# A change to a kernel

A Trainium2 kernel in raw Bass. Each change is traced through the code before it is run; then its result is given, and at the end why.

## The inputs

From the reference program:

~~~python
kernel_name = 'mk_flamingo_gated_d2_seqx_r4_f7d096'
~~~

The reference program's inputs, by name, type and shape:

~~~text
x: float32 [1, 2048, 256]
ctx_2048: float32 [1, 1601, 512]
mask_BxS2_if0: int32 [1, 1601]
mask_BxS2_ik0: int32 [1, 1601]
g_xattn: float32 [2]
g_ffn: float32 [2]
L0_xattn_W_in: float32 [256, 256]
L0_xattn_b_in: float32 [256]
L0_xattn_g_res: float32 [256]
L0_xattn_g_init: float32 [512]
L0_ffn_router_w: float32 [256, 8]
L0_ffn_router_b: float32 [8]
L0_ffn_w1: float32 [8, 256, 2048]
L0_ffn_w2: float32 [8, 1024, 256]
L1_xattn_b: float32 [1]
L1_ffn_rw1: float32 [256, 1024]
L1_ffn_rb1: float32 [1024]
L1_ffn_rw2: float32 [1024, 8]
L1_ffn_rb2: float32 [8]
L1_ffn_w1: float32 [8, 256, 1024]
L1_ffn_b1: float32 [8, 1024]
L1_ffn_w2: float32 [8, 1024, 256]
L1_ffn_b2: float32 [8, 256]
~~~

## The kernel

This version passes the check below. Parts that the changes do not touch are left out, as marked.

~~~python
from contextlib import ExitStack
import numpy as np
import concourse.bass as bass
from concourse import mybir
F32 = mybir.dt.float32
F32R = mybir.dt.float32r
I32 = mybir.dt.int32
U32 = mybir.dt.uint32
BF16 = mybir.dt.bfloat16
ALU = mybir.AluOpType
ACT = mybir.ActivationFunctionType
AX = mybir.AxisListType
P = 128
D = 256
T = 2048
NC = T // P
S2 = 1601
NK = 13
REM = S2 - 12 * P
E = 8
# ... lines 21 to 31 left out
def constants():
# ... lines 33 to 42 left out
    seg = np.ones((E, 32), np.float32)
# ... lines 44 to 54 left out
class Chain:
    def __init__(self, sem):
        self.sem, self.n = sem, 0
    def step(self, e, made):
        self.n += 1
        made.then_inc(self.sem, 1)
        e.wait_ge(self.sem, self.n)
def build(nc, cst, x, ctx_2048, plen, kmask, g_xattn, g_ffn, W_in, b_in, g_res, g_init, rw0, rb0, w01, w02,
          att_b, rw1, rb1, rw2, rb2, w11, w12, b12, out):
    es = ExitStack()
    with es:
        def sb(name, shape, dt=F32):
            return es.enter_context(nc.sbuf_tensor(name, shape, dt))[:, :]
        def sem(name):
            return es.enter_context(nc.semaphore(name))
        X = sb("X", [P, NC * D]).rearrange("p (c d) -> p c d", d=D)
        WS = [sb(f"WS{i}", [P, 6144]) for i in range(2)]
        KS = sb("KS", [P, E * NK * P], F32R).rearrange("p (h k) -> p h k", h=E)
        V = sb("V", [P, NK * D]).rearrange("p (c d) -> p c d", d=D)
        Z0 = sb("Z0", [P, 4096])
        Z1 = sb("Z1", [P, 4096])
        QS = [sb(f"QS{i}", [P, 2048], F32R).rearrange("p (h q) -> p h q", h=4) for i in range(2)]
        AK = [sb(f"AK{i}", [P, 1024], F32R).rearrange("p (h c) -> p h c", h=8) for i in range(2)]
        AU = [sb(f"AU{i}", [P, 512], F32R).rearrange("p (h c) -> p h c", h=4) for i in range(2)]
        MBH = sb("MBH", [P, 2 * NK], F32R)
        CT = sb("CT", [P, C_N])
# ... lines 81 to 84 left out
        PB = [PQ[:, 512 * i:512 * i + 512] for i in range(4)]
# ... lines 86 to 95 left out
        ident, ones = CT[:, C_ID:C_ID + P], CT[:, C_ONE:C_ONE + P]
        gates, tg, attb, gres = sm(4), sm(4), sm(1), sm(2)
        rw0s, rb0s, rb1s, rw2s, rb2s = sm(16), sm(8), sm(8), sm(64), sm(8)
        ssk, ssv, rs, mb = sm(NK), sm(NK), sm(NK), sm(NK)
        st6, mv, rst, rst2, nh = sm(NC * 6), sm(NC * 2), sm(NC), sm(NC), sm(16)
        flag = sm(4)
# ... lines 102 to 111 left out
        LOH = Z0[:, 2304:2304 + NK * P].rearrange("p (j q) -> p j q", q=P)
        iota128 = CT[:, C_I128:C_I128 + P]
        Win = Z0[:, 0:512].rearrange("p (k n) -> p k n", k=2)
        gIB, bIB = Z0[:, 512:768], Z0[:, 768:1024]
        U3 = [Z0[:, 1024 + 256 * i:1280 + 256 * i] for i in range(3)]
        DR = [Z0[:, 1792 + 256 * i:2048 + 256 * i] for i in range(2)]
        zero = WS[1][:, 3072:5120]
        HIN = [WS[1][:, 256 * i:256 * i + 256] for i in range(4)]
        HT = [WS[1][:, 1024 + 256 * i:1280 + 256 * i] for i in range(4)]
        DG = [WS[1][:, 2048 + 256 * i:2304 + 256 * i] for i in range(4)]
        XN, XT = HIN, HT
        FXL = [Z0[:, 256 * i:256 * i + 256] for i in range(2)]
        FXT = [Z0[:, 512 + 256 * i:768 + 256 * i] for i in range(2)]
        FS = [Z0[:, 1024 + 512 * i:1536 + 512 * i] for i in range(4)]
        FY = [Z0[:, 3072 + 256 * i:3328 + 256 * i] for i in range(2)]
        FB = [Z0[:, 3584 + 256 * i:3840 + 256 * i] for i in range(2)]
        GR = [Z1[:, 256 * i:256 * i + 256] for i in range(8)]
        RW1 = Z0[:, 0:2048].rearrange("p (k n) -> p k n", k=2)
# ... lines 130 to 140 stand in the diff
        LT = Z0[0:8, 2048:2560]
        mean = mv.rearrange("p (c s) -> p c s", s=2)[:, :, 0]
        var = mv.rearrange("p (c s) -> p c s", s=2)[:, :, 1]
        d_plen, d_x, d_cst, d_ctx, d_small = (sem(n) for n in ("d_plen", "d_x", "d_cst", "d_ctx", "d_small"))
        d_clear = [sem("d_clear0"), sem("d_clear1")]
        d_dep = [sem(f"d_dep{i}") for i in range(2)]
        d_dg = [sem(f"d_dg{i}") for i in range(4)]
        d_sc = [[sem(f"d_sc{l}{i}") for i in range(4)] for l in range(2)]
        d_up = [[sem(f"d_up{l}{i}") for i in range(2)] for l in range(2)]
        d_down = [[sem(f"d_down{l}{i}") for i in range(2)] for l in range(2)]
        d_bias = [sem(f"d_bias{i}") for i in range(2)]
        d_xl = [[sem(f"d_xl{l}{i}") for i in range(2)] for l in range(2)]
        d_y = [[sem(f"d_y{l}{i}") for i in range(2)] for l in range(2)]
        d_gr = [[sem(f"d_gr{l}{i}") for i in range(8)] for l in range(2)]
        d_rw1, d_out = sem("d_rw1"), sem("d_out")
        v_pad, p_set, a_tg = sem("v_pad"), sem("p_set"), sem("a_tg")
        v_len, t_plg, v_loh, v_hst, v_cn, v_plug = (sem(n) for n in ("v_len", "t_plg", "v_loh", "v_hst", "v_cn", "v_plug"))
        a_ss, v_pw, p_pw = sem("a_ss"), sem("v_pw"), sem("p_pw")
        v_u, t_dep, v_dep, v_win = sem("v_u"), sem("t_dep"), sem("v_dep"), sem("v_win")
        v_hin, t_hin, a_ht, t_h, v_x1 = sem("v_hin"), sem("t_hin"), sem("a_ht"), sem("t_h"), sem("v_x1")
        v_xn, t_xn, a_xt, t_lg = sem("v_xn"), sem("t_xn"), sem("a_xt"), sem("t_lg")
        v_la, a_ex, v_oh, t_rank, v_pos, v_eid, v_xs = (
            [sem(f"{n}{l}") for l in range(2)] for n in ("v_la", "a_ex", "v_oh", "t_rank", "v_pos", "v_eid", "v_xs"))
        v_flag, t_flag, v_mbh, v_ka, t_ka = (sem(n) for n in ("v_flag", "t_flag", "v_mbh", "v_ka", "t_ka"))
# ... lines 165 to 174 stand in the diff
        vc = Chain(sem("v_own"))
        pc = Chain(sem("p_own"))
# ... lines 177 to 215 stand in the diff
            def turned(ring, key, ins, done):
                b = ring["banks"][ring["n"] % len(ring["banks"])]
                ring["n"] += 1
                bank_of[key] = b
                if ring["free"].get(b):
                    e.wait_ge(*ring["free"][b])
                ring["free"][b] = done
                for i, v in enumerate(ins):
                    t = e.transpose(PB[b][:, i * P:i * P + P], v, ident)
                return t
# ... lines 226 to 228 left out
            e.matmul(PB[1][:, 0:NK], ones, lenf, start=True, stop=True)
            e.matmul(PB[2][:, 0:1], ones[0:1, :], lenf[0:1, 0:1], start=True, stop=True).then_inc(t_plg, 1)
# ... lines 231 to 236 left out
            e.matmul(PB[1][:, 0:NC], ones, hst, start=True, stop=True).then_inc(t_plg, 1)
            for c in range(NK):
                bank = PB[6 + c % 2][:, 0:D]
# ... lines 240 to 242 left out
                t = e.matmul(bank, CT[:, C_L:C_L + P], U3[c % 3], start=True, stop=c == 0)
                if c:
                    t = e.matmul(bank, CT[:, C_L2:C_L2 + P], U3[(c - 1) % 3], start=False, stop=True)
# ... lines 246 to 282 left out
            def ranks(l):
# ... lines 284 to 286 left out
                e.matmul(PB[5][:, 0:n], ones, OH[:, 0:n], start=True, stop=True).then_inc(t_rank[l], 1)
            ranks(0)
            e.wait_ge(v_flag, 1)
            e.matmul(PB[4][0:1, 0:P], flag[:, 0:1], ident, start=True, stop=True).then_inc(t_flag, 1)
            e.wait_ge(v_flag, 2)
            e.matmul(PB[4][:, 0:1], CT[0:1, C_ONE:C_ONE + P], flag[0:1, 1:2], start=True, stop=True).then_inc(t_flag, 1)
            def experts(l, nt, ring, extra):
                up_n = 2 * FF if l == 0 else FF
                def turn_x(i):
                    e.wait_ge(d_xl[l][i % 2], landed(i, 2))
                    turned(ring, ("x", l, i), [FXL[i % 2][:, k * P:k * P + P] for k in range(2)],
                           (a_tr[l], ring["n"] + 1)).then_inc(t_tr[l], 1)
                    bank_of["xt", l, i] = ring["n"]
                def up(c):
                    i, n = divmod(c, 2)
                    w = WS[i % 2][:, 0:2 * up_n].rearrange("p (k n) -> p k n", k=2)
                    if n == 0:
                        e.wait_ge(a_tr[l], bank_of["xt", l, i])
# ... lines 305 to 309 left out
                    for part in range(2 - l):
                        bank = PB[2 * (c % 2) + part] if l == 0 else PB[c % 4]
                        for j in range(4):
                            o = part * FF + (4 * n + j) * P
                            for k in range(2):
                                t = e.matmul(bank[:, j * P:j * P + P], w[:, k, o:o + P], FXT[i % 2][:, k * P:k * P + P],
                                             start=k == 0, stop=k == 1)
                        t.then_inc(t_up[l], 1)
                def down(c):
                    i, n = divmod(c, 2)
                    w = WS[i % 2][:, 4096:6144].rearrange("p (c n) -> p c n", c=8)
# ... lines 321 to 339 left out
            ring0 = {"banks": (4, 5), "n": 0, "free": {4: (v_flag, 3), 5: (v_flag, 3)}}
            def keys(c):
                if c % 2 == 0 and 1 <= c // 2 <= NK:
                    k = c // 2 - 1
                    e.wait_ge(v_ka, k + 1)
                    for f in range(2):
                        t = turned(ring0, ("k", k, f), [AK[k % 2][:, 4 * f + h, :].bitcast(F32) for h in range(4)],
                                   (a_tr[0], ring0["n"] + 1))
                        t.then_inc(t_tr[0], 1)
# ... lines 349 to 426 stand in the diff
                if f == 0 and g:
                    e.wait_ge(v_lt, g)
                e.matmul(PB[6][0:8, :], rw2s[:, 8 * f:8 * f + 8], HR[m % 2], start=f == 0, stop=f == 7).then_inc(t_lm, 1)
            for g in range(4):
                for t4 in range(4):
                    c = 4 * g + t4
                    e.wait_ge(v_xr, c + 1)
                    turned(ring, ("xr", c), [XR[c % 4][:, k * P:k * P + P] for k in range(2)],
                           (v_xg, c + 1)).then_inc(t_xr, 1)
                for f in range(9):
                    if f < 8:
# ... lines 438 to 440 left out
                        if m == 0:
                            e.wait_ge(d_rw1, 16)
                            e.wait_ge(a_p, 416)
                            e.wait_ge(v_rec, 8)
                            e.wait_ge(a_ot, 8)
# ... lines 446 to 454 left out
                for t4 in range(4):
                    c = 4 * g + t4
                    t = e.transpose(PB[7][:, c * E:c * E + E], LT[:, t4 * P:t4 * P + P], ident[0:8, 0:8])
# ... lines 458 to 460 left out
            ring1 = {"banks": (4, 5), "n": 0, "free": {}}
            experts(1, NT1, ring1, lambda c: None)
        @block.vector
        def _(e):
            def stats(c):
                vc.step(e, e.bn_stats(st6[:, 6 * c:6 * c + 6], X[:, c, :]))
                e.bn_aggr(mv[:, 2 * c:2 * c + 2], st6[:, 6 * c:6 * c + 6]).then_inc(vc.sem, 1)
                vc.n += 1
            def inv_std(a=0, b=NC):
                e.wait_ge(vc.sem, vc.n)
                e.tensor_scalar(rst[:, a:b], var[:, a:b], EPS, None, ALU.add).then_inc(v_pw, 1)
            e.memset(CK[:, 12, :], 0.0).then_inc(v_pad, 1)
            e.memset(V[:, 12, :], 0.0).then_inc(v_pad, 1)
# ... lines 474 to 478 left out
            vc.step(e, e.tensor_tensor_scan(hi, ones[:, 0:NK], PB[1][:, 0:NK], 0.0, ALU.mult, ALU.add))
            vc.step(e, e.tensor_tensor(hi, hi, PB[1][:, 0:NK], ALU.subtract))
            vc.step(e, e.tensor_tensor(vv, hi, PB[0][:, 0:NK], ALU.add))
            vc.step(e, e.tensor_single_scalar(hi, lenf, 0.0, ALU.is_equal))
            vc.step(e, e.scalar_tensor_tensor(vv, hi, 4.0e6, vv, ALU.mult, ALU.add))
            vc.step(e, e.tensor_scalar(poi, vv, -1.0, None, ALU.add))
            vc.step(e, e.tensor_single_scalar(poh, poi, 7, ALU.arith_shift_right))
            vc.step(e, e.tensor_copy(hi, poh))
            vc.step(e, e.scalar_tensor_tensor(lo, hi, -float(P), vv, ALU.mult, ALU.add))
            vc.step(e, e.tensor_scalar(lo, lo, -1.0, None, ALU.add))
            e.tensor_tensor(hoh, hi.unsqueeze(2).broadcast_to([P, NK, NC]),
                            iota128[:, 0:NC].unsqueeze(1).broadcast_to([P, NK, NC]), ALU.is_equal)
            e.tensor_tensor(LOH, lo.unsqueeze(2).broadcast_to([P, NK, P]),
                            iota128.unsqueeze(1).broadcast_to([P, NK, P]), ALU.is_equal).then_inc(v_loh, 1)
# ... lines 493 to 496 left out
            vc.step(e, e.tensor_tensor_scan(cn, ones[:, 0:NC], PB[1][:, 0:NC], 0.0, ALU.mult, ALU.add))
            vc.step(e, e.tensor_tensor(cn, cn, PB[1][:, 0:NC], ALU.subtract))
            vc.step(e, e.tensor_tensor(cn, cn, PB[0][:, 0:NC], ALU.add))
            vc.step(e, e.tensor_single_scalar(wrp[:, 0:1], PB[2][:, 0:1], 0.0, ALU.is_equal))
            vc.step(e, e.tensor_single_scalar(wrp[:, 1:2], hst[:, 15:16], 0.0, ALU.is_equal))
            vc.step(e, e.tensor_tensor(wrp[:, 2:3], wrp[:, 0:1], wrp[:, 1:2], ALU.mult))
            e.scalar_tensor_tensor(cn[:, 15:16], CT[:, C_LAST:C_LAST + 1], wrp[:, 2:3], cn[:, 15:16],
                                   ALU.mult, ALU.add).then_inc(v_cn, 1)
            e.wait_ge(v_cn, 1)
            vc.step(e, e.tensor_scalar(tt, cn, 1.0, float(S2 - 1), ALU.subtract, ALU.min))
# ... lines 507 to 510 left out
            vc.step(e, e.tensor_tensor(rs, ssk, ssv, ALU.add))
            e.tensor_scalar(rs, rs, 1.0 / (2 * D), EPS, ALU.mult, ALU.add).then_inc(v_pw, 1)
            e.wait_ge(p_pw, 1)
            vc.step(e, e.tensor_scalar(rs, rs, float(np.float32(np.exp(-0.001))), None, ALU.mult))
            def evac_dep(c):
# ... lines 516 to 518 left out
                e.tensor_tensor(DR[c % 2], PB[6 + c % 2][:, 0:D], bIB, ALU.add).then_inc(v_dep, 1)
            e.wait_ge(d_small, 192)
            for c in range(NK):
                if c >= 3:
                    e.wait_ge(t_dep, c - 1)
                e.scalar_tensor_tensor(U3[c % 3], CK[:, c, :], rs[:, c:c + 1], gIB, ALU.mult, ALU.mult).then_inc(v_u, 1)
# ... lines 525 to 534 left out
            e.tensor_scalar(rst2, rst2, EPS, None, ALU.add).then_inc(v_pw, 1)
            e.wait_ge(p_pw, 3)
            vc.step(e, e.tensor_tensor(rst2, rst2, rst, ALU.mult))
            for k in range(2):
                e.tensor_scalar(Win[:, k, :], Win[:, k, :], gres[:, k:k + 1], None, ALU.mult).then_inc(v_win, 1)
            for c in range(NC + 2):
                if c < NC:
                    if c >= 4:
                        e.wait_ge(t_hin, c - 3)
                    e.tensor_scalar(HIN[c % 4], X[:, c, :], mean[:, c:c + 1], rst2[:, c:c + 1], ALU.subtract,
                                    ALU.mult).then_inc(v_hin, 1)
                b = c - 2
                if 0 <= b < NC:
# ... lines 548 to 552 left out
                    e.scalar_tensor_tensor(X[:, b, :], DG[b % 4], tg[:, 0:1], X[:, b, :], ALU.mult,
                                           ALU.add).then_inc(v_x1, 1)
                    e.wait_ge(v_x1, b + 1)
                    stats(b)
            def route(l, rb, nt, logits):
# ... lines 558 to 572 left out
                if picks == 1:
                    e.tensor_tensor(a3, l3, m1.unsqueeze(2).broadcast_to([P, NC, E]), ALU.subtract).then_inc(v_la[l], 1)
# ... lines 575 to 577 left out
                else:
                    vc.step(e, e.scalar_tensor_tensor(l3, oh[:, 0:NC, :], -3.0e38, l3, ALU.mult, ALU.add))
                    pick(1, m2)
                    e.tensor_tensor(tt, m2, m1, ALU.subtract).then_inc(v_la[l], 1)
# ... lines 582 to 585 left out
                e.tensor_scalar(pr[:, 0:cc], pr[:, 0:cc], tg[:, 2 + l:3 + l], None, ALU.mult).then_inc(v_oh[l], 1)
# ... lines 587 to 595 left out
                vc.step(e, e.tensor_tensor_scan(bi, ones[:, 0:E], nti, 0.0, ALU.mult, ALU.add))
                vc.step(e, e.tensor_tensor(bas, bi, nti, ALU.subtract))
                vc.step(e, e.tensor_scalar(bas, bas, float(P), None, ALU.mult))
                r3 = rk[:, 0:n].rearrange("p (e c) -> p e c", e=E)
                vc.step(e, e.tensor_tensor(r3, r3, bas.unsqueeze(2).broadcast_to([P, E, cc]), ALU.add))
                vc.step(e, e.tensor_tensor(rk[:, 0:n], rk[:, 0:n], OH[:, 0:n], ALU.mult))
                vc.step(e, e.tensor_reduce(pos[:, 0:cc], rk[:, 0:n].rearrange("p (e c) -> p c e", e=E), AX.X, ALU.add))
                e.tensor_copy(posi[:, 0:cc], pos[:, 0:cc]).then_inc(v_pos[l], 1)
                b7 = sc7[:, 0:nt * 7].rearrange("p (t e) -> p t e", e=7)
                vc.step(e, e.tensor_tensor(b7, CT[:, C_IOT:C_IOT + nt].unsqueeze(2).broadcast_to([P, nt, 7]),
                                           bi[:, 0:7].unsqueeze(1).broadcast_to([P, nt, 7]), ALU.is_ge))
                vc.step(e, e.tensor_reduce(mxx[:, 0:nt], b7, AX.X, ALU.add))
# ... lines 608 to 610 left out
            for c in range(NC):
                if c >= 4:
                    e.wait_ge(t_xn, c - 3)
                e.tensor_scalar(XN[c % 4], X[:, c, :], mean[:, c:c + 1], rst[:, c:c + 1], ALU.subtract,
                                ALU.mult).then_inc(v_xn, 1)
# ... lines 616 to 618 left out
            for c in range(NC):
                if c >= 4:
                    e.wait_ge(d_sc[0][c % 4], landed(c - 4, 4))
                e.tensor_scalar(XN[c % 4], X[:, c, :], mean[:, c:c + 1], rst[:, c:c + 1], ALU.subtract,
                                ALU.mult).then_inc(v_xs[0], 1)
            vc.step(e, e.tensor_scalar(mb[:, 0:NK], mski, -MASKED, MASKED, ALU.mult, ALU.add))
            vc.step(e, e.tensor_scalar(mb[:, 0:NK], mb[:, 0:NK], attb[:, 0:1], None, ALU.add))
            vc.step(e, e.tensor_tensor(mb[:, 12:13], mb[:, 12:13], CT[:, C_PAD:C_PAD + 1], ALU.add))
            vc.step(e, e.tensor_copy(MBH[:, 0:NK], mb))
            vc.step(e, e.tensor_tensor(MBH[:, NK:2 * NK], mb, MBH[:, 0:NK].bitcast(F32), ALU.subtract))
            vc.step(e, e.tensor_copy(ssk, mski))
            e.tensor_reduce(flag[:, 0:1], ssk, AX.X, ALU.max).then_inc(v_flag, 1)
            e.wait_ge(t_flag, 1)
            e.tensor_reduce(flag[0:1, 1:2], PB[4][0:1, 0:P], AX.X, ALU.max).then_inc(v_flag, 1)
            e.wait_ge(t_flag, 2)
            e.tensor_scalar(flag[:, 2:3], PB[4][:, 0:1], 32.0 ** -0.5, None, ALU.mult).then_inc(v_flag, 1)
            e.wait_ge(v_flag, 3)
            def experts(l, nt, extra):
                def gated(c):
# ... lines 638 to 640 left out
                    e.tensor_tensor(h, h, PB[2 * (c % 2) + 1], ALU.mult).then_inc(v_h, 1)
                def out_row(i):
# ... lines 643 to 648 left out
                    else:
                        e.wait_ge(d_bias[i % 2], landed(i, 2))
                        e.tensor_tensor(FY[i % 2], y, FB[i % 2], ALU.add).then_inc(v_y[l], 1)
# ... lines 652 to 657 left out
            def keys(c):
                if c % 2 == 1 and c // 2 < NK:
                    k = c // 2
                    a = AK[k % 2]
                    k3 = CK[:, k, :].rearrange("p (h d) -> p h d", h=E)
                    if k == 0:
                        e.wait_ge(p_set, 16)
                    if k >= 2:
                        e.wait_ge(t_tr[0], bank_of["kt", k - 2, 1])
                    e.tensor_copy(a[:, :, 0:32], k3).then_inc(vc.sem, 1)
                    vc.n += 1
                    e.tensor_copy(a[:, :, 32:64], k3)
                    for j, o in ((0, 96), (1, 98)):
                        e.tensor_copy(a[:, :, o:o + 1], MBH[:, j * NK + k:j * NK + k + 1].bitcast(F32)
                                      .unsqueeze(1).broadcast_to([P, E, 1]))
                    e.wait_ge(vc.sem, vc.n)
                    e.tensor_tensor(a[:, :, 64:96], k3, a[:, :, 0:32].bitcast(F32), ALU.subtract).then_inc(v_ka, 1)
            experts(0, NT0, keys)
            def added(g):
                for c in range(4 * g, 4 * g + 4):
                    e.wait_ge(d_gr[0][c % 8], landed(c, 8))
                    e.scalar_tensor_tensor(X[:, c, :], GR[c % 8], pr[:, c:c + 1], X[:, c, :], ALU.mult,
                                           ALU.add).then_inc(v_x2, 1)
# ... lines 681 to 756 stand in the diff
            query_norms(0, 4)
            for i, _ in enumerate(maxima(0)):
                if i in (8, 20, 32):
                    added((i + 4) // 12)
# ... lines 761 to 770 stand in the diff
            for g in range(4):
                for t4 in range(4):
                    c = 4 * g + t4
                    if c >= 4:
                        e.wait_ge(t_xr, c - 3)
                    e.tensor_scalar(XR[c % 4], X[:, c, :], mean[:, c:c + 1], rst[:, c:c + 1], ALU.subtract,
                                    ALU.mult).then_inc(v_xr, 1)
                    e.wait_ge(t_xr, c + 1)
                    if g >= 2:
                        e.wait_ge(t_hr, 8 * (g - 2) + 8)
                    e.tensor_copy(XG[g % 2][:, :, t4 * P:t4 * P + P],
                                  PB[bank_of["xr", c]][:, 0:D].rearrange("p (k q) -> p k q", k=2)).then_inc(v_xg, 1)
# ... lines 783 to 789 left out
            for c in range(NC):
                if c >= 4:
                    e.wait_ge(d_sc[1][c % 4], 2 * landed(c - 4, 4))
                e.tensor_scalar(XR[c % 4], X[:, c, :], mean[:, c:c + 1], rst[:, c:c + 1], ALU.subtract,
                                ALU.mult).then_inc(v_xs[1], 1)
            experts(1, NT1, lambda c: None)
            for c in range(NC):
                for k in range(2):
                    s = (2 * c + k) % 8
                    e.wait_ge(d_gr[1][s], landed(c, 4))
                    e.scalar_tensor_tensor(X[:, c, :], GR[s], pr[:, k * NC + c:k * NC + c + 1], X[:, c, :], ALU.mult,
                                           ALU.add).then_inc(v_x4, 1)
                    e.wait_ge(v_x4, 2 * c + k + 1)
        @block.scalar
        def _(e):
# ... lines 805 to 808 left out
            e.dma_start(V[:, 0:12, :], ctx_2048[0:12 * P, D:2 * D].rearrange("(c p) d -> p c d", p=P)).then_inc(d_ctx, 16)
            e.dma_start(V[0:REM, 12, :], ctx_2048[12 * P:S2, D:2 * D]).then_inc(d_ctx, 16)
            e.dma_start(mski, kmask).then_inc(d_ctx, 16)
            e.wait_ge(d_small, 192)
            e.wait_ge(p_set, 1)
# ... lines 814 to 818 left out
            e.activation(tg, gates, ACT.Tanh).then_inc(a_tg, 1)
            e.wait_ge(d_ctx, 80)
            for c in range(NK):
                e.activation(PB[4][:, 0:D], CK[:, c, :], ACT.Square, accum_out=ssk[:, c:c + 1]).then_inc(a_ss, 1)
                e.activation(PB[5][:, 0:D], V[:, c, :], ACT.Square, accum_out=ssv[:, c:c + 1]).then_inc(a_ss, 1)
# ... lines 824 to 835 left out
            e.activation(la, la, ACT.Exp).then_inc(a_ex[0], 1)
            def experts(l, nt, extra):
                def turn_x(i):
                    e.wait_ge(t_tr[l], bank_of["xt", l, i])
                    if i >= 2:
                        e.wait_ge(t_up[l], (2 - l) * 2 * (i - 1))
                    e.activation(FXT[i % 2], PB[bank_of["x", l, i]][:, 0:D], ACT.Copy).then_inc(a_tr[l], 1)
                def gated(c):
                    i, n = divmod(c, 2)
# ... lines 845 to 849 left out
                    else:
                        for j in range(4):
                            o = 2 * FF + 4 * n + j
                            t = e.activation(FS[c % 4][:, j * P:j * P + P], PB[c % 4][:, j * P:j * P + P], ACT.Silu,
                                             bias=WS[i % 2][:, o:o + 1])
# ... lines 855 to 862 left out
            def keys(c):
                if c % 2 == 0 and 1 <= c // 2 <= NK:
                    k = c // 2 - 1
                    for f in range(2):
                        e.wait_ge(t_tr[0], bank_of["kt", k, f])
                        e.activation(KS[:, 4 * f:4 * f + 4, k * P:k * P + P],
                                     PB[bank_of["k", k, f]].rearrange("p (h k) -> p h k", h=4),
                                     ACT.Copy).then_inc(a_tr[0], 1)
            experts(0, NT0, keys)
            def maxima(n):
                q = QS[n % 2]
                def turn_q(t4):
                    j = 4 * n + t4
                    e.wait_ge(t_q, j + 1)
                    if n >= 2 and t4 == 0:
                        e.wait_ge(t_s, 52 * (n - 1))
                    e.activation(q[:, :, t4 * P:t4 * P + P], PB[bank_of["q", j]].rearrange("p (h k) -> p h k", h=4),
                                 ACT.Copy).then_inc(a_q, 1)
# ... lines 881 to 923 stand in the diff
                if m >= 2:
                    e.wait_ge(t_lm, m - 1)
                e.activation(HR[m % 2], PB[m % 3], ACT.Silu, bias=rb1s[:, f:f + 1]).then_inc(a_hr, 1)
            e.wait_ge(v_la[1], 1)
            e.activation(tt, tt, ACT.Exp).then_inc(a_ex[1], 1)
            experts(1, NT1, lambda c: None)
        @block.gpsimd
        def _(e):
            e.memset(zero, 0.0).then_inc(p_set, 1)
            e.memset(nh, -0.5).then_inc(p_set, 1)
            for t in AK + AU:
                e.memset(t[:, :, 96:128].bitcast(F32), 0.0).then_inc(p_set, 1)
            for t in AU:
                e.memset(t[:, :, 0:96].bitcast(F32), 0.0).then_inc(p_set, 1)
            e.wait_ge(p_set, 8)
            for t in AU:
# ... lines 940 to 947 stand in the diff
            power(rs, 1)
            power(rst, 2)
            power(rst2, 3)
            e.wait_ge(v_plug, 1)
            e.wait_ge(d_dep[0], landed(NK - 1, 2))
            e.wait_ge(d_dep[1], landed(NK - 2, 2))
            for c in range(NC):
                if c >= 4:
                    e.wait_ge(v_x1, c - 3)
                e.indirect_dma_start(DG[c % 4], None, dep_d, bass.IndirectOffsetOnAxis(
                    ap=plugi[:, c:c + 1].bitcast(U32), axis=0)).then_inc(d_dg[c % 4], 16)
            power(rst, 4)
# ... lines 960 to 963 left out
                e.indirect_dma_start(xs0, bass.IndirectOffsetOnAxis(ap=posi[:, c:c + 1].bitcast(U32), axis=0),
                                     XN[c % 4], None).then_inc(d_sc[0][c % 4], 16)
            def fetched(g):
                for c in range(4 * g, 4 * g + 4):
                    if c >= 8:
                        e.wait_ge(v_x2, c - 7)
                    e.indirect_dma_start(GR[c % 8], None, ys0, bass.IndirectOffsetOnAxis(
                        ap=posi[:, c:c + 1].bitcast(U32), axis=0)).then_inc(d_gr[0][c % 8], 16)
# ... lines 972 to 1000 stand in the diff
            for c in range(NC):
                e.wait_ge(v_xs[1], c + 1)
                for k in range(2):
                    j = k * NC + c
                    e.indirect_dma_start(xs1, bass.IndirectOffsetOnAxis(ap=posi[:, j:j + 1].bitcast(U32), axis=0),
                                         XR[c % 4], None).then_inc(d_sc[1][c % 4], 16)
            e.wait_ge(d_y[1][0], landed(NT1 - 1, 2))
            e.wait_ge(d_y[1][1], landed(NT1 - 2, 2))
# ... lines 1009 to 1017 left out
        def _(e):
            e.dma_start(leni, plen).then_inc(d_plen, 16)
            for c in range(0, NC, 4):
                e.dma_start(X[:, c:c + 4, :], x[c * P:(c + 4) * P, :].rearrange("(c p) d -> p c d", p=P)).then_inc(d_x, 16)
# ... lines 1022 to 1036 left out
            def experts(l, nt, xs, ys, w_up, w_down):
                up_n = 4 * FF if l == 0 else 2 * FF + 8
                regs = {}
                def load_up(i):
# ... lines 1041 to 1045 left out
                    e.dma_start(WS[i % 2][:, 0:up_n], w_up[bass.ds(regs[i] * P, P), :]).then_inc(d_up[l][i % 2], 16)
                def load_down(i):
                    if i >= 2:
                        e.wait_ge(t_down[l], 2 * (i - 2) + 2)
                    e.dma_start(WS[i % 2][:, 4096:6144], w_down[bass.ds(regs[i] * P, P), :]).then_inc(d_down[l][i % 2], 16)
# ... lines 1051 to 1055 left out
                def load_x(i):
                    if i >= 2:
                        e.wait_ge(t_tr[l], bank_of["xt", l, i - 2])
# ... lines 1059 to 1088 left out
            for c in range(NC):
                e.wait_ge(v_x4, 2 * c + 2)
                e.dma_start(out[c * P:(c + 1) * P, :], X[:, c, :]).then_inc(d_out, 16)
# ... lines 1092 to 1142 left out
~~~

## The check

Each version is built for the chip and then run in the instruction-level simulator with its race detector on. The run must end, and the outputs must be finite and agree with the reference within bounds. A version can fail by a data race, a semaphore race, a deadlock, NaN or inf, wrong values, a read of memory that it has not written, or a refusal by the build. The simulator fills memory that was never written with NaN and refuses most reads of bytes that still belong to an earlier tile.

## Change 1, to the kernel above

~~~diff
--- before.py
+++ after.py
@@ -130,11 +130,11 @@
         QT = [Z0[:, 2048 + 128 * i:2176 + 128 * i] for i in range(2)]
         REC, OT = Z0[:, 2304:2816], Z0[:, 2816:3328]
         MP = [Z0[:, 3328 + 16 * i:3344 + 16 * i] for i in range(2)]
-        MX, NM = Z0[:, 3360:3364], Z0[:, 3364:3368]
-        RT = Z0[:, 3368:3384]
+        MX = Z0[:, 3360:3364]
         PT = [Z1[:, 512 * i:512 * i + 512] for i in range(8)]
+        PT += [WS[0][:, 2048 + 512 * i:2560 + 512 * i] for i in range(8)]
         ACC = [WS[i][:, 0:2048] for i in range(2)]
-        PIECE = NK * P // 4
+        PIECE = 402
         XR = [Z1[:, 256 * i:256 * i + 256] for i in range(4)]
         XG = [Z1[:, 1024 + 1024 * i:2048 + 1024 * i].rearrange("p (k q) -> p k q", k=2) for i in range(2)]
         HR = [Z1[:, 3072 + 512 * i:3584 + 512 * i] for i in range(2)]
@@ -165,10 +165,10 @@
         t_tr, a_tr, t_up, t_down, v_y = (
             [sem(f"{n}{l}") for l in range(2)] for n in ("t_tr", "a_tr", "t_up", "t_down", "v_y"))
         a_silu, v_h, a_h = sem("a_silu"), sem("v_h"), sem("a_h")
-        v_x2, v_q, t_q, a_q, t_pc, v_pc, v_nm, t_m, a_m = (
-            sem(n) for n in ("v_x2", "v_q", "t_q", "a_q", "t_pc", "v_pc", "v_nm", "t_m", "a_m"))
-        t_s, a_p, p_acc, t_v, v_rec, a_ot, t_rec, v_rt, t_ot, v_ot, v_x3 = (
-            sem(n) for n in ("t_s", "a_p", "p_acc", "t_v", "v_rec", "a_ot", "t_rec", "v_rt", "t_ot", "v_ot", "v_x3"))
+        v_x2, v_qn, p_q, t_q, a_q, t_pc, v_pc, v_m, t_m, a_m = (
+            sem(n) for n in ("v_x2", "v_qn", "p_q", "t_q", "a_q", "t_pc", "v_pc", "v_m", "t_m", "a_m"))
+        t_s, a_p, p_acc, t_v, v_rec, a_ot, v_ot, t_ot, v_x3 = (
+            sem(n) for n in ("t_s", "a_p", "p_acc", "t_v", "v_rec", "a_ot", "v_ot", "t_ot", "v_x3"))
         t_xr, v_xr, v_xg, t_hr, a_hr, t_lm, v_lt, t_lt = (
             sem(n) for n in ("t_xr", "v_xr", "v_xg", "t_hr", "a_hr", "t_lm", "v_lt", "t_lt"))
         v_x4 = sem("v_x4")
@@ -177,39 +177,39 @@
         bank_of = {}
         def landed(i, slots):
             return 16 * (i // slots + 1)
-        def val6(n, kc):
-            return 80 * n + 4 * kc + 4 * (kc // 2)
         def val_done(n, kc, hh):
-            return val6(n, kc) + hh + (5 if kc % 2 else 1)
+            before = 80 * n + 4 * kc + 4 * max(0, (kc - 1) // 2)
+            return before + hh + (5 if kc and kc % 2 == 0 else 1)
         def acc_done(n, kc, hh):
-            return 28 * n + 4 * (kc // 2) + hh + 1
-        def interleaved(maxima, scores, values, attended, into_x, last_stats):
-            late = []
+            return 24 * n + 4 * (max(kc, 1) // 2) + hh + 1
+        def on_pool(kc):
+            return kc == 0 or kc % 2 == 1
+        def interleaved(maxima, scores, values, attended, turned_out, into_x):
             side = iter(())
             for step in range(8 * NK + 1):
                 n, kc = divmod(step, NK)
                 if kc == 0:
-                    for _ in side:
-                        pass
                     side = maxima(n + 1) if n < 7 else iter(())
-                for half in range(2):
-                    if n < 8:
-                        scores(n, kc, 2 * half)
-                        scores(n, kc, 2 * half + 1)
+                    next(side, None)
+                left = (5, 5, 6)[kc % 3] if kc < NK - 1 else 0
+                if n < 8:
+                    for hh in range(4):
+                        scores(n, kc, hh)
+                        if kc:
+                            next(side, None)
+                        if kc == 3 and hh == 1 and n:
+                            into_x(n - 1)
+                    for _ in range(left - (4 if kc else 0)):
                         next(side, None)
-                    if step:
-                        m, j = divmod(step - 1, NK)
-                        values(m, j, 6 + half)
-                        next(side, None)
-                        next(side, None)
-                if step and j == NK - 1:
-                    attended(m)
-                    late.append(m)
-                if kc == 3 and late:
-                    into_x(late.pop())
-                    if n == 7:
-                        last_stats()
-            into_x(late.pop())
+                if step:
+                    m, j = divmod(step - 1, NK)
+                    values(m, j)
+                    if j == NK - 1:
+                        attended(m)
+                if kc == 2 and n and n < 8:
+                    turned_out(n - 1)
+            turned_out(7)
+            into_x(7)
         block = es.enter_context(nc.Block())
         @block.tensor
         def _(e):
@@ -349,78 +349,76 @@
                         bank_of["kt", k, f] = ring0["n"]
             experts(0, NT0, ring0, keys)
             ring = {"banks": (4, 5, 3), "n": 0, "free": dict(ring0["free"])}
-            count = {"s": 0}
             def maxima(n):
                 hf = n % 2
                 q = QS[n % 2]
                 def turn_q(t4):
                     j = 4 * n + t4
-                    e.wait_ge(v_q, j + 1)
+                    e.wait_ge(p_q, j + 1)
                     turned(ring, ("q", j), [AK[j % 2][:, h, :].bitcast(F32) for h in range(4)],
                            (a_q, j + 1)).then_inc(t_q, 1)
                 def turn_m(t4):
                     j = 4 * n + t4
-                    e.wait_ge(v_nm, j + 1)
+                    e.wait_ge(v_m, j + 1)
                     turned(ring, ("m", j), [AU[j % 2][:, h, :].bitcast(F32) for h in range(4)],
                            (a_m, j + 1)).then_inc(t_m, 1)
+                turn_q(0)
                 yield
-                turn_q(0)
                 for t4 in range(4):
                     e.wait_ge(a_q, 4 * n + t4 + 1)
-                    for h in range(4):
-                        for s in range(4):
-                            r = 16 * (4 * n + t4) + 4 * h + s
-                            b = ring["banks"][ring["n"] % 3]
-                            ring["n"] += 1
-                            bank_of["pc", r] = b
-                            if ring["free"].get(b):
-                                e.wait_ge(*ring["free"][b])
-                            ring["free"][b] = (v_pc, r + 1)
-                            e.matmul(PB[b][:, 0:PIECE], q[:, h, t4 * P:t4 * P + P],
-                                     KS[:, 4 * hf + h, s * PIECE:(s + 1) * PIECE], start=True,
-                                     stop=True).then_inc(t_pc, 1)
-                            if 4 * h + s == 4 and t4:
-                                turn_m(t4 - 1)
-                            if 4 * h + s == 13 and t4 < 3:
-                                turn_q(t4 + 1)
-                            yield
-                yield
-                yield
+                    for i in range(16):
+                        h, s = divmod(i, 4)
+                        r = 16 * (4 * n + t4) + i
+                        b = ring["banks"][ring["n"] % 3]
+                        ring["n"] += 1
+                        bank_of["pc", r] = b
+                        if ring["free"].get(b):
+                            e.wait_ge(*ring["free"][b])
+                        ring["free"][b] = (v_pc, r + 1)
+                        e.matmul(PB[b][:, 0:PIECE], q[:, h, t4 * P:t4 * P + P],
+                                 KS[:, 4 * hf + h, s * PIECE:(s + 1) * PIECE], start=True,
+                                 stop=True).then_inc(t_pc, 1)
+                        if i == 6 and t4 < 3:
+                            turn_q(t4 + 1)
+                        if i == 8 and t4:
+                            turn_m(t4 - 1)
+                        yield
                 turn_m(3)
-                yield
             def scores(n, kc, hh):
-                g = count["s"]
-                count["s"] += 1
+                g = 52 * n + 4 * kc + hh
                 if kc == 0 and hh == 0:
                     e.wait_ge(a_m, 4 * n + 4)
                 if g >= 3:
                     e.wait_ge(a_p, g - 2)
                 e.matmul(PB[g % 3], KS[:, 4 * (n % 2) + hh, kc * P:kc * P + P], QS[n % 2][:, hh, :],
                          start=True, stop=True).then_inc(t_s, 1)
-            def values(n, kc, bank):
+            def summed(n, kc, start, stop, src):
+                for hh in range(4):
+                    e.matmul(PB[7][32 * hh:32 * hh + 32, :], ones[:, 0:32], src(hh), start=start, stop=stop,
+                             tile_position=(0, 32 * hh)).then_inc(t_v, 1)
+            def values(n, kc):
                 hf = n % 2
-                e.wait_ge(a_p, 52 * n + 4 * kc + 4)
+                g = 52 * n + 4 * kc
+                e.wait_ge(a_p, g + 4)
                 if kc == 0 and n:
-                    e.wait_ge(v_rec, n)
                     e.wait_ge(a_ot, n)
-                if bank == 7 and kc % 2 == 0 and kc < NK - 1:
-                    return
                 for hh in range(4):
-                    src = PT[(52 * n + 4 * kc + hh) % 8]
-                    if bank == 7 and kc == NK - 1:
-                        e.wait_ge(p_acc, acc_done(n, kc, hh))
-                        src = ACC[n % 2][:, 512 * hh:512 * hh + 512]
-                    lhs = V[:, kc, (4 * hf + hh) * 32:(4 * hf + hh) * 32 + 32] if bank == 6 else ones[:, 0:32]
-                    e.matmul(PB[bank][32 * hh:32 * hh + 32, :], lhs, src, start=kc == bank - 6, stop=kc == NK - 1,
+                    e.matmul(PB[6][32 * hh:32 * hh + 32, :], V[:, kc, (4 * hf + hh) * 32:(4 * hf + hh) * 32 + 32],
+                             PT[(g + hh) % 16], start=kc == 0, stop=kc == NK - 1,
                              tile_position=(0, 32 * hh)).then_inc(t_v, 1)
-            def into_x(n):
-                e.wait_ge(v_rec, n + 1)
-                turned(ring, ("r", n), [REC[:, j * P:j * P + P] for j in range(4)], (v_rt, n + 1)).then_inc(t_rec, 1)
-                e.wait_ge(a_ot, n + 1)
-                turned(ring, ("o", n), [OT[:, j * P:j * P + P] for j in range(4)], (v_ot, n + 1)).then_inc(t_ot, 1)
+                if not on_pool(kc):
+                    if kc == 2 and n:
+                        e.wait_ge(v_rec, n)
+                    summed(n, kc, kc == 2, False, lambda hh: PT[(g + hh) % 16])
+                if kc == NK - 1:
+                    e.wait_ge(p_acc, acc_done(n, NK - 2, 3))
+                    summed(n, kc, False, True, lambda hh: ACC[n % 2][:, 512 * hh:512 * hh + 512])
+            def turned_out(n):
+                e.wait_ge(v_ot, n + 1)
+                turned(ring, ("o", n), [OT[:, j * P:j * P + P] for j in range(4)], (v_x3, n + 1)).then_inc(t_ot, 1)
             for _ in maxima(0):
                 pass
-            interleaved(maxima, scores, values, lambda n: None, into_x, lambda: None)
+            interleaved(maxima, scores, values, lambda n: None, turned_out, lambda n: None)
             def lm(g, f):
                 m = 8 * g + f
                 e.wait_ge(a_hr, m + 1)
@@ -681,76 +679,47 @@
                     e.wait_ge(v_x2, c + 1)
                     stats(c)
             def query_norms(a, b):
-                vc.step(e, e.tensor_scalar(rst2[:, a:b], rst[:, a:b], flag[:, 2:3], None, ALU.mult))
-            def queries(n, t4):
-                qg, hf = divmod(n, 2)
-                c = 4 * qg + t4
-                j = 4 * n + t4
-                a, qt = AK[j % 2], QT[j % 2]
-                q3 = qt.rearrange("p (h d) -> p h d", h=4)
-                if j >= 2:
-                    e.wait_ge(t_q, j - 1)
-                else:
-                    e.wait_ge(t_tr[0], bank_of["kt", NK - 1, 1])
-                vc.step(e, e.tensor_scalar(qt, X[:, c, hf * P:hf * P + P], mean[:, c:c + 1], rst2[:, c:c + 1],
-                                           ALU.subtract, ALU.mult))
-                if j < 2:
-                    for o, v in ((96, 1.0), (97, 0.0), (98, 1.0), (99, 0.0)):
-                        e.memset(a[:, 0:4, o:o + 1].bitcast(F32), v)
-                e.tensor_copy(a[:, 0:4, 0:32], q3).then_inc(vc.sem, 1)
-                vc.n += 1
-                e.tensor_copy(a[:, 0:4, 64:96], q3)
-                e.wait_ge(vc.sem, vc.n)
-                e.tensor_tensor(a[:, 0:4, 32:64], q3, a[:, 0:4, 0:32].bitcast(F32), ALU.subtract).then_inc(v_q, 1)
-            def negated(j):
+                e.tensor_scalar(rst2[:, a:b], rst[:, a:b], flag[:, 2:3], None, ALU.mult).then_inc(v_qn, 1)
+            def split(j):
                 au = AU[j % 2]
+                mp = MP[j % 2].rearrange("p (h s) -> p h s", s=4)
                 e.wait_ge(v_pc, 16 * j + 16)
                 if j >= 2:
                     e.wait_ge(t_m, j - 1)
-                vc.step(e, e.tensor_reduce(MX, MP[j % 2].rearrange("p (h s) -> p h s", s=4), AX.X, ALU.max))
-                vc.step(e, e.tensor_scalar(NM, MX, -1.0, None, ALU.mult))
-                vc.step(e, e.tensor_copy(au[:, :, 97:98], NM.unsqueeze(2)))
-                e.tensor_tensor(au[:, :, 99:100], NM.unsqueeze(2), au[:, :, 97:98].bitcast(F32),
-                                ALU.subtract).then_inc(v_nm, 1)
+                e.tensor_reduce(MX, mp, AX.X, ALU.max)
+                vc.step(e, e.tensor_reduce(au[:, :, 97:98], mp, AX.X, ALU.max))
+                e.tensor_tensor(au[:, :, 99:100], MX.unsqueeze(2), au[:, :, 97:98].bitcast(F32),
+                                ALU.subtract).then_inc(v_m, 1)
             def maxima(n):
-                queries(n, 0)
                 yield
                 for t4 in range(4):
                     j = 4 * n + t4
                     for i in range(16):
                         r = 16 * j + i
                         e.wait_ge(t_pc, r + 1)
+                        if i == 0 and j >= 2:
+                            e.wait_ge(v_m, j - 1)
                         e.tensor_reduce(MP[j % 2][:, i:i + 1], PB[bank_of["pc", r]][:, 0:PIECE], AX.X,
                                         ALU.max).then_inc(v_pc, 1)
-                        if i == 8 and t4 < 3:
-                            queries(n, t4 + 1)
+                        if i == 15:
+                            split(j)
                         yield
-                    negated(j)
-                yield
-                yield
-                yield
             def attended(n):
                 e.wait_ge(t_v, 80 * n + 80)
-                if n:
-                    e.wait_ge(t_rec, n)
-                e.tensor_copy(REC, PB[7]).then_inc(v_rec, 1)
+                e.reciprocal(REC, PB[7]).then_inc(v_rec, 1)
+                e.wait_ge(v_rec, n + 1)
+                e.wait_ge(a_ot, n + 1)
+                e.tensor_tensor(OT, OT, REC, ALU.mult).then_inc(v_ot, 1)
             def into_x(n):
                 qg, hf = divmod(n, 2)
-                e.wait_ge(t_rec, n + 1)
-                e.reciprocal(RT, PB[bank_of["r", n]].rearrange("p (g d) -> p g d", d=32)[:, :, 0]).then_inc(v_rt, 1)
                 e.wait_ge(t_ot, n + 1)
-                e.wait_ge(v_rt, n + 1)
-                e.tensor_tensor(OT.rearrange("p (g d) -> p g d", d=32),
-                                PB[bank_of["o", n]].rearrange("p (g d) -> p g d", d=32),
-                                RT.unsqueeze(2).broadcast_to([P, 16, 32]), ALU.mult).then_inc(v_ot, 1)
-                e.wait_ge(v_ot, n + 1)
                 v = X[:, 4 * qg:4 * qg + 4, hf * P:hf * P + P]
-                e.scalar_tensor_tensor(v, OT.rearrange("p (c d) -> p c d", c=4), tg[:, 1:2], v, ALU.mult,
+                e.scalar_tensor_tensor(v, PB[bank_of["o", n]].rearrange("p (c d) -> p c d", c=4), tg[:, 1:2], v, ALU.mult,
                                        ALU.add).then_inc(v_x3, 1)
-            def last_stats():
-                e.wait_ge(v_x3, 6)
-                for c in range(NC - 4):
-                    stats(c)
+                if hf:
+                    e.wait_ge(v_x3, n + 1)
+                    for c in range(4 * qg, 4 * qg + 4):
+                        stats(c)
             added(0)
             inv_std(0, 4)
             e.wait_ge(p_pw, 5)
@@ -761,10 +730,7 @@
             inv_std(4, NC)
             e.wait_ge(p_pw, 6)
             query_norms(4, NC)
-            interleaved(maxima, lambda *a: None, lambda *a: None, attended, into_x, last_stats)
-            e.wait_ge(v_x3, 8)
-            for c in range(NC - 4, NC):
-                stats(c)
+            interleaved(maxima, lambda *a: None, lambda *a: None, attended, lambda n: None, into_x)
             inv_std()
             e.wait_ge(p_pw, 7)
             e.wait_ge(t_v, 640)
@@ -881,43 +847,39 @@
                 def turn_m(t4):
                     j = 4 * n + t4
                     e.wait_ge(t_m, j + 1)
-                    e.wait_ge(v_pc, 16 * j + 16)
                     e.activation(q[96:128, :, t4 * P:t4 * P + P],
                                  PB[bank_of["m", j]][96:128, :].rearrange("p (h k) -> p h k", h=4),
                                  ACT.Copy).then_inc(a_m, 1)
+                turn_q(0)
                 yield
-                turn_q(0)
                 for t4 in range(4):
                     for i in range(16):
-                        if i == 4 and t4:
+                        if i == 6 and t4 < 3:
+                            turn_q(t4 + 1)
+                        if i == 8 and t4:
                             turn_m(t4 - 1)
-                        if i == 13 and t4 < 3:
-                            turn_q(t4 + 1)
                         yield
-                yield
-                yield
                 turn_m(3)
-                yield
             def scores(n, kc, hh):
                 g = 52 * n + 4 * kc + hh
                 e.wait_ge(t_s, g + 1)
-                if g >= 8:
-                    m, rest = divmod(g - 8, 52)
+                if g >= 16:
+                    m, rest = divmod(g - 16, 52)
                     k, h = divmod(rest, 4)
                     e.wait_ge(t_v, val_done(m, k, h))
-                    if k % 2 == 0:
+                    if on_pool(k):
                         e.wait_ge(p_acc, acc_done(m, k, h))
                 else:
                     e.wait_ge(v_x2, NC)
-                e.activation(PT[g % 8], PB[g % 3], ACT.Exp).then_inc(a_p, 1)
+                e.activation(PT[g % 16], PB[g % 3], ACT.Exp).then_inc(a_p, 1)
             def attended(n):
                 e.wait_ge(t_v, 80 * n + 80)
                 if n:
-                    e.wait_ge(v_x3, n)
+                    e.wait_ge(t_ot, n)
                 e.activation(OT, PB[6], ACT.Copy).then_inc(a_ot, 1)
             for _ in maxima(0):
                 pass
-            interleaved(maxima, scores, lambda *a: None, attended, lambda n: None, lambda: None)
+            interleaved(maxima, scores, lambda *a: None, attended, lambda n: None, lambda n: None)
             for m in range(32):
                 f = m % 8
                 e.wait_ge(t_hr, m + 1)
@@ -940,8 +902,8 @@
                 e.memset(t[:, :, 96:97].bitcast(F32), 1.0).then_inc(p_set, 1)
                 e.memset(t[:, :, 98:99].bitcast(F32), 1.0).then_inc(p_set, 1)
             for t in AK:
-                e.memset(t[:, :, 97:98].bitcast(F32), 1.0).then_inc(p_set, 1)
-                e.memset(t[:, :, 99:100].bitcast(F32), 1.0).then_inc(p_set, 1)
+                e.memset(t[:, :, 97:98].bitcast(F32), -1.0).then_inc(p_set, 1)
+                e.memset(t[:, :, 99:100].bitcast(F32), -1.0).then_inc(p_set, 1)
             def power(v, n):
                 e.wait_ge(v_pw, n)
                 e.tensor_tensor(v, v, nh[:, 0:v.shape[1]], ALU.pow).then_inc(p_pw, 1)
@@ -972,29 +934,59 @@
             e.wait_ge(d_y[0][0], landed(NT0 - 1, 2))
             e.wait_ge(d_y[0][1], landed(NT0 - 2, 2))
             e.wait_ge(v_y[0], NT0)
+            def queries(j):
+                n, t4 = divmod(j, 4)
+                qg, hf = divmod(n, 2)
+                c = 4 * qg + t4
+                a, qt = AK[j % 2], QT[j % 2]
+                q3 = qt.rearrange("p (h d) -> p h d", h=4)
+                e.wait_ge(v_qn, 2 if qg else 1)
+                if j < 2:
+                    e.wait_ge(t_tr[0], bank_of["kt", NK - 1, 1])
+                    for o, v in ((96, 1.0), (97, 0.0), (98, 1.0), (99, 0.0)):
+                        e.memset(a[:, 0:4, o:o + 1].bitcast(F32), v)
+                else:
+                    e.wait_ge(t_q, j - 1)
+                pc.step(e, e.tensor_scalar(qt, X[:, c, hf * P:hf * P + P], mean[:, c:c + 1], rst2[:, c:c + 1],
+                                           ALU.subtract, ALU.mult))
+                e.tensor_copy(a[:, 0:4, 64:96], q3)
+                pc.step(e, e.tensor_copy(a[:, 0:4, 0:32], q3))
+                e.tensor_tensor(a[:, 0:4, 32:64], q3, a[:, 0:4, 0:32].bitcast(F32), ALU.subtract).then_inc(p_q, 1)
             fetched(0)
             fetched(1)
             power(rst[:, 0:4], 5)
+            queries(0)
+            queries(1)
             fetched(2)
             fetched(3)
+            queries(2)
+            queries(3)
             power(rst[:, 4:NC], 6)
+            queries(4)
+            queries(5)
+            def maxima(n):
+                yield
+                for t4 in range(4):
+                    for i in range(16):
+                        if i == 2 and t4 == 0:
+                            queries(4 * n + 2)
+                        if i == 6 and t4 < 3 and 4 * n + t4 + 3 < 32:
+                            queries(4 * n + t4 + 3)
+                        yield
             def scores(n, kc, hh):
-                if kc % 2:
+                if not on_pool(kc) or kc == 0:
                     return
                 g = 52 * n + 4 * kc + hh
                 acc = ACC[n % 2][:, 512 * hh:512 * hh + 512]
                 e.wait_ge(a_p, g + 1)
-                if kc == 0:
+                if kc == 1:
                     if n >= 2:
-                        e.wait_ge(t_v, val6(n - 2, NK - 1) + 4 + hh + 1)
-                    e.tensor_copy(acc, PT[g % 8]).then_inc(p_acc, 1)
+                        e.wait_ge(t_v, 80 * (n - 1))
+                    e.tensor_tensor(acc, PT[(g - 4) % 16], PT[g % 16], ALU.add).then_inc(p_acc, 1)
                 else:
                     e.wait_ge(p_acc, acc_done(n, kc - 2, hh))
-                    e.tensor_tensor(acc, acc, PT[g % 8], ALU.add).then_inc(p_acc, 1)
-            for n in range(8):
-                for kc in range(NK):
-                    for hh in range(4):
-                        scores(n, kc, hh)
+                    e.tensor_tensor(acc, acc, PT[g % 16], ALU.add).then_inc(p_acc, 1)
+            interleaved(maxima, scores, lambda *a: None, lambda n: None, lambda n: None, lambda n: None)
             power(rst, 7)
             e.wait_ge(v_pos[1], 1)
             e.wait_ge(d_clear[1], 80)
~~~

### Trace

1. Hunks in order.
   - Layout: `NM`, `RT` go; `PT` gains 8 slots in `WS[0][:, 2048:6144]`; `PIECE` is 402.
   - Semaphores: `v_qn`, `p_q`, `v_m` come; `v_q`, `v_nm`, `t_rec`, `v_rt` go.
   - Helpers: `val_done`, `acc_done`, `on_pool`, a new `interleaved` schedule.
   - Tensor: pieces, `summed` into bank 7, `turned_out`.
   - Vector: `split`; the reciprocal is taken before the transpose; statistics move into `into_x`.
   - Scalar: 16 `PT` slots, moved turns, one `v_pc` wait removed.
   - GpSimd: key columns 97/99 become -1.0; `queries` arrive; sums restart at kc 1.

2. Does each `maxima` generator finish in time? Per n: kc 0 gives 1+5 = 6 `next` calls; kc 1..11 give 5,6,5,5,6,5,5,6,5,5,6 = 59; kc 12 gives 4. The total is 69. Tensor needs 1+64+1 = 66, and the 66th falls at kc 12, hh 0, where `turn_m(3)` runs. Vector's last `split` is the 65th, at kc 11. `scores(n+1, 0, 0)` waits `a_m` 4(n+1)+4, so its producers are issued earlier.

3. `t_v` counts. Per n there are 52 V matmuls, 24 sums for kc 2..12 even, and 4 from ACC: 80. `val_done(0,2,0)` = 8+0+5 = 13: two chunks of 4, four V matmuls, then the first sum. `val_done(0,3,0)` = 12+4+1 = 17, correct. For kc 12, before = 48+20 = 68, and its sum for hh 0 is the 73rd, equal to 68+5. The Trainium skill (TensorE) states matmuls complete in program order, so these counts name one instruction.

4. `p_acc` counts. GpSimd issues 4 at each kc of 1,3,..,11, 24 per n. `acc_done(n,0,hh)` = 24n+hh+1, the kc 1 add that reads `PT[(g - 4) % 16]`. kc 11 gives 24n+20+hh+1. Chunks 0,1,3,..,11 sit in ACC and 2,4,..,12 go straight to bank 7: every chunk once.

5. `PT` reuse. Scalar at g = 16 (kc 4) waits `val_done(0,0,0)` = 1 and `p_acc` 1, both readers of slot 0. At g = 24 (kc 6) the old tile is kc 2, read only on tensor: wait 13. At n = 1, kc 0, g = 52, the old tile is g 36, kc 9: both waits taken. Reuse is ordered.

6. Are bytes in `WS[0][:, 2048:6144]` still expert weights on first write? g < 16 waits `v_x2` NC, which follows the gathers from `ys0`, which follow `d_y` and `v_y[0]`. Weight reads are done. Layer 1 loads use expert registers; the first-load lines are left out. Their ids come from routing after vector's `e.wait_ge(t_v, 640)`, and all `PT` readers are behind that.

7. GpSimd's `queries`. Before `interleaved`: 0..5. `maxima(n)` adds 4n+2, 4n+3, 4n+4, 4n+5, so maxima(1) does 6..9 and maxima(7) does 30, 31. All 32 appear once. `queries(7)` waits `t_q` 6, the turn of j = 5, issued at the same place (t4 0, i 6), and that turn needs `p_q` 6, already issued. `queries(8)` and `queries(9)` pair likewise with turns of 6 and 7.

8. Startup loop? `fetched(3)` needs `v_x2` 8, from `added(1)` at index 8, which needs `t_pc` 8. Tensor passes `turn_q(1)` with `p_q` 2, given by `queries(1)` before `fetched(2)`. `queries(2)`, `queries(3)` follow, and tensor asks for `p_q` 3 only at t4 1. `power(...,6)` waits for vector to finish maxima(0), which needs only `p_q` 4. No cycle.

9. Data for queries. `v_qn` 1 covers `rst2[:, 0:4]` and the means; 2 covers the rest and all `added`. `AK[j % 2]` and `QT` rewrites wait `t_q` j-1, the turn of j-2. The copy to 0:32 is waited through `pc.step` before the subtraction. The first two wait for the last key transpose.

10. Signs. Keys hold -1 in 97/99; AU holds max and its remainder. During pieces the query has 0 there, so the product subtracts max only after `turn_m`. Scalar's removed `v_pc` wait: `t_m` follows tensor's wait `v_m`, which follows `split`'s `v_pc` 16j+16, and piece readers are ordered.

11. `split`. Is `MX` complete when read? The following reduce is stepped, and ScalarE/VectorE queues are strict FIFO per the Trainium skill (PSUM); completion of the later one covers the earlier as both write through the same pipe. Whether the builder takes a max reduce into a float32r `[P,4,1]` output is not stated by the Trainium skill; it is no accumulation, and the same number of elements comes out. A rounding difference in max cancels in softmax. MP reuse waits `v_m` j-1.

12. PIECE 402: four pieces reach 1608, at least 1601 and at most 1664; 402 fp32 fit a bank. All KS columns read are written.

13. Ring of banks 4, 5, 3. `turned_out(n-1)` comes at the end of kc 2, after 17 nexts (t4 0, i 15). Next pieces i 0 and i 1 use the other banks; i 2, after hh 2, needs `v_x3` n. Vector runs `into_x(n-1)` after i 1. It closes. At i 8 with t4 1 or 2, `turn_m` reuses the bank of `turn_q`, whose `a_q` scalar issued at i 6.

14. Outputs. Values for the next n wait `a_ot` n before bank 6, and `v_rec` n at kc 2 before bank 7, the first write there. Scalar's OT rewrite waits `t_ot` n; REC's rewrite follows `t_v`, behind tensor's `v_ot` wait. Bank 7 rows 32hh..32hh+31 repeat head hh's sum, matching OT's rows, so multiplying before transposing is right. `into_x` has one PSUM input.

15. Statistics. `into_x` at odd n waits `v_x3` n+1, then rewrites mean for four chunks; queries for both halves precede its transpose. n = 1,3,5,7 cover 16 chunks, then `inv_std()`. Later `PB[7]` use waits `v_rec` 8.

16. No fault found. The riskiest access is `PT[8..15]` over WS[0], closed by `e.wait_ge(v_x2, NC)` and the `val_done`/`acc_done` waits. The remaining doubt is the builder's view of the float32r reduce. The forecast is a pass.

Verdict before the run: it passes the check (chance of passing: 82 in 100).

### Result

The version passed the check. It also gave the right result on a Trainium2 chip.

## Why change 1 passed

A near version deadlocked:

~~~text
DeadlockException: Deadlock detected!
simulate(): machine quiescent with 52 timeline(s) still parked — deadlock:
  core 0 I-12211: parked on SemWait { wait: SyncWait { sync_type: semaphore, id: 225, ant_name: Some("a_p"), wait_mode: sem_ge_imm, wait_value: Some(68), wait_reg: None }, receive_overhead_ns: 8 }
  core 0 I-13751: parked on SemWait { wait: SyncWait { sync_type: semaphore, id: 193, ant_name: Some("v_eid1"), wait_mode: sem_ge_imm, wait_value: Some(1), wait_reg: None }, receive_overhead_ns: 0 }
[cut]
~~~

From that version to this one:

~~~diff
--- before.py
+++ after.py
@@ -198,4 +198,6 @@
                         if kc:
                             next(side, None)
+                        if kc == 3 and hh == 1 and n:
+                            into_x(n - 1)
                     for _ in range(left - (4 if kc else 0)):
                         next(side, None)
@@ -207,6 +209,4 @@
                 if kc == 2 and n and n < 8:
                     turned_out(n - 1)
-                if kc == 3 and n:
-                    into_x(n - 1)
             turned_out(7)
             into_x(7)
@@ -969,9 +969,9 @@
                 for t4 in range(4):
                     for i in range(16):
+                        if i == 2 and t4 == 0:
+                            queries(4 * n + 2)
                         if i == 6 and t4 < 3 and 4 * n + t4 + 3 < 32:
                             queries(4 * n + t4 + 3)
                         yield
-                if 4 * n + 6 < 32:
-                    queries(4 * n + 6)
             def scores(n, kc, hh):
                 if not on_pool(kc) or kc == 0:
~~~

The tightest place is the three-bank ring 4, 5, 3. `turned_out(n - 1)` takes a bank at the end of kc 2, after 17 `next` calls. In kc 3, pieces i 0 and i 1 take the other two banks. Piece i 2, after `scores` hh 2, takes the transpose's bank, so tensor waits for `v_x3` n of that output. The line `if kc == 3 and hh == 1 and n:` makes vector run `into_x(n - 1)` right after i 1, so the increment comes before vector asks for piece i 2.

In the near version `into_x(n - 1)` stood at the end of the kc 3 step. Vector waited on `t_pc` for i 2 while tensor waited on `v_x3` before issuing i 2. Tensor then never issued the scores for n 1, kc 3, hh 3, which is g = 52 + 12 + 3 = 67. The printed wait for `a_p` 68 fits GpSimd's `e.wait_ge(a_p, g + 1)` at that g. The message names no engine, so this match is likely; `v_eid1` is parked further downstream. The deciding rule is in the code: an engine blocked on a wait issues nothing behind it.

The near version also called `queries(4 * n + 6)`, starting with `maxima(1)`, so index 6 was never built. Now `queries(4 * n + 2)` builds it.

The trace in hindsight. The forecast was right. Step 13 decided it: it put i 2's need for `v_x3` beside vector's `into_x(n-1)` after i 1. Step 7 recounted the queries as 0 to 31, each once, which closes the near version's other gap. Step 11 rested its `MX` order on queue order plus an assumed common pipe. The Trainium skill's Vector page gives better support: a semaphore removed the measured stale read, and here `vc.step` waits on the increment of the later reduce. Step 11's doubt about a max reduce into a float32r output is settled: the build took it, and simulator and chip runs were right. Step 6 leaned partly on left-out first-load lines.

To carry over. When a transpose joins a rotating PSUM ring inside interleaved per-engine schedules, find the piece that next reuses its bank, and check that the freeing engine releases it before that engine waits for that same piece. When prefetch calls are moved, list every index once from the first to the last.
